# Expert-weight preparation on GpSimd: the rounded high halves come in by casting DMA, and the schedule of slot opening, gathers and adds is rearranged

A Trainium2 kernel in raw Bass, reviewed for correctness before it was run.

## The reference

~~~python
import numpy as np
import jax
import jax.numpy as jnp
def _softmax(x, axis=-1):
    return jax.nn.softmax(x, axis=axis)
def _gelu(x):
    return jax.nn.gelu(x, approximate=True)
def _silu(x):
    return jax.nn.silu(x)
def _sigmoid(x):
    return jax.nn.sigmoid(x)
def _layernorm(x, axis=-1, eps=1e-05):
    m = jnp.mean(x, axis=axis, keepdims=True)
    v = jnp.var(x, axis=axis, keepdims=True)
    return (x - m) / jnp.sqrt(v + eps)
def _scatter_add(tgt, idx, src, axis=0):
    return tgt.at[idx].add(src)
def _segment_sum(src, seg, n):
    return jax.ops.segment_sum(src, seg, n)
kernel_name = 'mk_early_fusion_d1_tok_img1024_r4_4831ce'
def setup_inputs(seed: int=0):
    np.random.seed(seed)
    _w = jnp.asarray
    def _rec_inputs():
        import jax
        import jax.numpy as jnp
        _rk = jax.random.key(seed)
        x = -0.00016672 + 0.999947 * jax.random.normal(jax.random.fold_in(_rk, 1), (16, 3, 96, 96), jnp.float32)
        txt = 0.434251 + 1.14597 * jax.random.normal(jax.random.fold_in(_rk, 2), (16, 32, 256), jnp.float32)
        return (x, txt)
    x, txt = _rec_inputs()
    def _L0_tok_setup():
        import jax, jax.numpy as jnp
        import numpy as np
        DIM = 256
        IMG = 96
        P = 16
        C = 3
        TEMP = 10000.0
        EPS = 1e-05
        PATCH_DIM = C * P * P
        HP = IMG // P
        def layernorm(x, gamma, beta):
            mu = jnp.mean(x, axis=-1, keepdims=True)
            var = jnp.var(x, axis=-1, keepdims=True)
            return (x - mu) * jax.lax.rsqrt(var + EPS) * gamma + beta
        def posemb_sincos_2d(h, w, dim, dtype):
            y, x = jnp.meshgrid(jnp.arange(h), jnp.arange(w), indexing='ij')
            omega = jnp.arange(dim // 4, dtype=jnp.float32) / (dim // 4 - 1)
            omega = 1.0 / TEMP ** omega
            y = y.reshape(-1)[:, None] * omega[None, :]
            x = x.reshape(-1)[:, None] * omega[None, :]
            pe = jnp.concatenate((jnp.sin(x), jnp.cos(x), jnp.sin(y), jnp.cos(y)), axis=1)
            return pe.astype(dtype)
        key = jax.random.key(seed)
        ks = jax.random.split(key, 8)
        B = 64
        img = jax.random.normal(ks[0], (B, C, IMG, IMG), dtype=jnp.float32)
        cls_token = jax.random.normal(ks[1], (1, 1, DIM), dtype=jnp.float32)
        cls_pos_embedding = jax.random.normal(ks[2], (1, 1, DIM), dtype=jnp.float32)
        ln1_g = jnp.ones((PATCH_DIM,), jnp.float32)
        ln1_b = jnp.zeros((PATCH_DIM,), jnp.float32)
        W = jax.random.normal(ks[3], (PATCH_DIM, DIM), dtype=jnp.float32) / np.sqrt(PATCH_DIM)
        bias = jnp.zeros((DIM,), jnp.float32)
        ln2_g = jnp.ones((DIM,), jnp.float32)
        ln2_b = jnp.zeros((DIM,), jnp.float32)
        return {'img': img, 'cls_token': cls_token, 'cls_pos_embedding': cls_pos_embedding, 'ln1_g': ln1_g, 'ln1_b': ln1_b, 'W': W, 'bias': bias, 'ln2_g': ln2_g, 'ln2_b': ln2_b}
    _L0_tok_all = _L0_tok_setup()
    _L0_tok_in = {k: v for k, v in _L0_tok_all.items() if k in ('cls_token', 'cls_pos_embedding', 'ln1_g', 'ln1_b', 'W', 'bias', 'ln2_g', 'ln2_b')}
    del _L0_tok_all
    def _L0_attn_setup():
        import jax, jax.numpy as jnp
        import numpy as np
        B, M, D = (8, 512, 256)
        def _rope_tables(m, d):
            i = jnp.arange(d // 2, dtype=jnp.float32)
            theta = jnp.power(jnp.float32(10000.0), -2.0 * (i - 1.0) / d)
            ang = jnp.arange(m, dtype=jnp.float32)[:, None] * theta[None, :]
            return (jnp.cos(ang), jnp.sin(ang))
        def _rotate(t, cos, sin):
            te, to = (t[..., 0::2], t[..., 1::2])
            re = te * cos + to * sin
            ro = -te * sin + to * cos
            return jnp.stack([re, ro], axis=-1).reshape(t.shape)
        key = jax.random.key(seed)
        kx, kq, kk, kv = jax.random.split(key, 4)
        x = jax.random.normal(kx, (B, M, D), dtype=jnp.float32)
        wq = jax.random.normal(kq, (D, D), dtype=jnp.float32) * 0.02
        wk = jax.random.normal(kk, (D, D), dtype=jnp.float32) * 0.02
        wv = jax.random.normal(kv, (D, D), dtype=jnp.float32) * 0.02
        return {'x': x, 'wq': wq, 'wk': wk, 'wv': wv}
    _L0_attn_all = _L0_attn_setup()
    _L0_attn_in = {k: v for k, v in _L0_attn_all.items() if k in ('wq', 'wk', 'wv')}
    del _L0_attn_all
    def _L0_ffn_setup():
        import jax, jax.numpy as jnp
        import numpy as np
        H, F, E_SHARED, E_ROUTED, K = (256, 1024, 1, 8, 2)
        def _expert(x, w_up, w_down):
            h = jax.nn.gelu(jnp.einsum('bsh,hf->bsf', x, w_up), approximate=False)
            return jnp.einsum('bsf,fh->bsh', h, w_down)
        key = jax.random.key(seed)
        ks = jax.random.split(key, 6)
        x = jax.random.normal(ks[0], (4, 512, H), dtype=jnp.float32)
        s = 0.02
        shared_up = jax.random.normal(ks[1], (E_SHARED, H, F), dtype=jnp.float32) * s
        shared_down = jax.random.normal(ks[2], (E_SHARED, F, H), dtype=jnp.float32) * s
        routed_up = jax.random.normal(ks[3], (E_ROUTED, H, F), dtype=jnp.float32) * s
        routed_down = jax.random.normal(ks[4], (E_ROUTED, F, H), dtype=jnp.float32) * s
        router_w = jax.random.normal(ks[5], (H, E_ROUTED), dtype=jnp.float32) * s
        return {'x': x, 'shared_up': shared_up, 'shared_down': shared_down, 'routed_up': routed_up, 'routed_down': routed_down, 'router_w': router_w}
    _L0_ffn_all = _L0_ffn_setup()
    _L0_ffn_in = {k: v for k, v in _L0_ffn_all.items() if k in ('shared_up', 'shared_down', 'routed_up', 'routed_down', 'router_w')}
    del _L0_ffn_all
    return {'x': x, 'txt': txt, 'L0_tok_cls_token': _L0_tok_in['cls_token'], 'L0_tok_cls_pos_embedding': _L0_tok_in['cls_pos_embedding'], 'L0_tok_ln1_g': _L0_tok_in['ln1_g'], 'L0_tok_ln1_b': _L0_tok_in['ln1_b'], 'L0_tok_W': _L0_tok_in['W'], 'L0_tok_bias': _L0_tok_in['bias'], 'L0_tok_ln2_g': _L0_tok_in['ln2_g'], 'L0_tok_ln2_b': _L0_tok_in['ln2_b'], 'L0_attn_wq': _L0_attn_in['wq'], 'L0_attn_wk': _L0_attn_in['wk'], 'L0_attn_wv': _L0_attn_in['wv'], 'L0_ffn_shared_up': _L0_ffn_in['shared_up'], 'L0_ffn_shared_down': _L0_ffn_in['shared_down'], 'L0_ffn_routed_up': _L0_ffn_in['routed_up'], 'L0_ffn_routed_down': _L0_ffn_in['routed_down'], 'L0_ffn_router_w': _L0_ffn_in['router_w']}
def reference(x, txt, L0_tok_cls_token, L0_tok_cls_pos_embedding, L0_tok_ln1_g, L0_tok_ln1_b, L0_tok_W, L0_tok_bias, L0_tok_ln2_g, L0_tok_ln2_b, L0_attn_wq, L0_attn_wk, L0_attn_wv, L0_ffn_shared_up, L0_ffn_shared_down, L0_ffn_routed_up, L0_ffn_routed_down, L0_ffn_router_w):
    import jax
    import jax.numpy as jnp
    def _L0_tok_ref(img, cls_token, cls_pos_embedding, ln1_g, ln1_b, W, bias, ln2_g, ln2_b):
        import jax, jax.numpy as jnp
        import numpy as np
        DIM = 256
        IMG = 96
        P = 16
        C = 3
        TEMP = 10000.0
        EPS = 1e-05
        PATCH_DIM = C * P * P
        HP = IMG // P
        def layernorm(x, gamma, beta):
            mu = jnp.mean(x, axis=-1, keepdims=True)
            var = jnp.var(x, axis=-1, keepdims=True)
            return (x - mu) * jax.lax.rsqrt(var + EPS) * gamma + beta
        def posemb_sincos_2d(h, w, dim, dtype):
            y, x = jnp.meshgrid(jnp.arange(h), jnp.arange(w), indexing='ij')
            omega = jnp.arange(dim // 4, dtype=jnp.float32) / (dim // 4 - 1)
            omega = 1.0 / TEMP ** omega
            y = y.reshape(-1)[:, None] * omega[None, :]
            x = x.reshape(-1)[:, None] * omega[None, :]
            pe = jnp.concatenate((jnp.sin(x), jnp.cos(x), jnp.sin(y), jnp.cos(y)), axis=1)
            return pe.astype(dtype)
        b = img.shape[0]
        x = img.reshape(b, C, HP, P, HP, P)
        x = jnp.transpose(x, (0, 2, 4, 3, 5, 1))
        x = x.reshape(b, HP, HP, PATCH_DIM)
        x = layernorm(x, ln1_g, ln1_b)
        x = jnp.einsum('bhwp,pd->bhwd', x, W) + bias
        x = layernorm(x, ln2_g, ln2_b)
        pe = posemb_sincos_2d(HP, HP, DIM, x.dtype)
        x = x.reshape(b, HP * HP, DIM) + pe[None]
        cls_tokens = jnp.broadcast_to(cls_token + cls_pos_embedding, (b, 1, DIM))
        return jnp.concatenate((cls_tokens, x), axis=1)
    def _L0_attn_ref(x, wq, wk, wv):
        import jax, jax.numpy as jnp
        import numpy as np
        B, M, D = (8, 512, 256)
        def _rope_tables(m, d):
            i = jnp.arange(d // 2, dtype=jnp.float32)
            theta = jnp.power(jnp.float32(10000.0), -2.0 * (i - 1.0) / d)
            ang = jnp.arange(m, dtype=jnp.float32)[:, None] * theta[None, :]
            return (jnp.cos(ang), jnp.sin(ang))
        def _rotate(t, cos, sin):
            te, to = (t[..., 0::2], t[..., 1::2])
            re = te * cos + to * sin
            ro = -te * sin + to * cos
            return jnp.stack([re, ro], axis=-1).reshape(t.shape)
        b, m, d = x.shape
        q = x @ wq.T
        k = x @ wk.T
        v = x @ wv.T
        cos, sin = _rope_tables(m, d)
        qr = _rotate(q, cos, sin)
        kr = _rotate(k, cos, sin)
        scale = 1.0 / jnp.sqrt(jnp.float32(d))
        scores = jnp.einsum('bqd,bkd->bqk', qr, kr) * scale
        attn = jax.nn.softmax(scores, axis=-1)
        return jnp.einsum('bqk,bkd->bqd', attn, v)
    def _L0_ffn_ref(x, shared_up, shared_down, routed_up, routed_down, router_w):
        import jax, jax.numpy as jnp
        import numpy as np
        H, F, E_SHARED, E_ROUTED, K = (256, 1024, 1, 8, 2)
        def _expert(x, w_up, w_down):
            h = jax.nn.gelu(jnp.einsum('bsh,hf->bsf', x, w_up), approximate=False)
            return jnp.einsum('bsf,fh->bsh', h, w_down)
        shared_out = jnp.zeros_like(x)
        for i in range(E_SHARED):
            shared_out = shared_out + _expert(x, shared_up[i], shared_down[i])
        probs = jax.nn.softmax(jnp.einsum('bsh,he->bse', x, router_w), axis=-1)
        top_k_prob, top_k_idx = jax.lax.top_k(probs, K)
        onehot = jax.nn.one_hot(top_k_idx, E_ROUTED, dtype=x.dtype)
        gates = jnp.einsum('bsk,bske->bse', top_k_prob, onehot)
        routed_out = jnp.zeros_like(x)
        for e in range(E_ROUTED):
            y = _expert(x, routed_up[e], routed_down[e])
            routed_out = routed_out + gates[..., e:e + 1] * y
        return shared_out + routed_out + x
    h = _L0_tok_ref(x, L0_tok_cls_token, L0_tok_cls_pos_embedding, L0_tok_ln1_g, L0_tok_ln1_b, L0_tok_W, L0_tok_bias, L0_tok_ln2_g, L0_tok_ln2_b)
    h = jnp.concatenate([h, txt], axis=1)
    h = h + _L0_attn_ref(_layernorm(h, axis=-1), L0_attn_wq, L0_attn_wk, L0_attn_wv)
    h = h + _L0_ffn_ref(_layernorm(h, axis=-1), L0_ffn_shared_up, L0_ffn_shared_down, L0_ffn_routed_up, L0_ffn_routed_down, L0_ffn_router_w)
    return h
_drawn_inputs = setup_inputs
def setup_inputs(seed=0):
    import zlib
    import numpy as np
    out = dict(_drawn_inputs(seed))
    spreads = {'L0_tok_ln1_g': (1.0, 0.2),
     'L0_tok_ln1_b': (0.0, 0.1),
     'L0_tok_bias': (0.0, 0.1),
     'L0_tok_ln2_g': (1.0, 0.2),
     'L0_tok_ln2_b': (0.0, 0.1)}
    factors = {'L0_attn_wq': 8.0,
     'L0_attn_wk': 8.0,
     'L0_ffn_routed_up': 4.599,
     'L0_ffn_routed_down': 4.481,
     'L0_ffn_router_w': 5.043}
    for name, (base, spread) in spreads.items():
        noise = np.random.default_rng([zlib.crc32(name.encode()), seed]).standard_normal(out[name].shape)
        drawn = base * np.exp(spread * noise) if base else spread * noise
        out[name] = jnp.asarray(drawn.astype(out[name].dtype))
    for name, factor in factors.items():
        out[name] = (out[name] * factor).astype(out[name].dtype)
    return out
~~~

## The kernel before

This version passed the check below.

Parts that the change does not touch are left out, as marked.

~~~python
from contextlib import ExitStack
import concourse.bass as bass
from concourse import mybir
F32 = mybir.dt.float32
F32R = mybir.dt.float32r
I32 = mybir.dt.int32
U32 = mybir.dt.uint32
ALU = mybir.AluOpType
ACT = mybir.ActivationFunctionType
AX = mybir.AxisListType
P = 128
NB, NPATCH, NTXT, D, F, NE = 16, 36, 32, 256, 1024, 8
SEQ = 1 + NPATCH + NTXT
T = NB * SEQ
PATCH = 768
EPS = 1e-5
KD = D // P
KF = F // P
TOK, NTOK = 96, 6
NPT = -(-NB * NPATCH // P)
TROWS = [min(P, NB * NPATCH - P * i) for i in range(NPT)]
KP = PATCH // P
GB = 4
NG = NB // GB
GT = GB * SEQ
QSCALE = 1.0 / 16.0
NT = -(-T // P)
TPAD = NT * P
ROWS = [min(P, T - P * i) for i in range(NT)]
LAG = 3
SG = 3
NSG = NT // SG
SN = SG * P
TILES = (2 * T - 1) // P + NE
CAP = -(-T // P)
RING = 4
HB = 5
EW = 2 * KD * F
UPW = KD * F
NX = NE + 1
GROUPS_OF = [-(-min(SN * (q + 1), T) // GT) for q in range(NSG)]
FREE_ROWS = 13
EMPTY_AT = 4
S_VALID, S_RANK, S_THR, S_TILE = 0, NT, NT + NE, NT + NE + CAP
S_TOK = S_TILE + TILES
S_SPARE = S_TOK + NT
S_ONE = S_SPARE + 1
NSMALL = S_ONE + NE
def fusion_layer(nc, patches, txt, cls_token, cls_pos, ln1_gb, tok_w, tok_bias, ln2_g, ln2_b,
                 wq, wk, wv, w_up, w_dn, router_w, c_mats, c_small, c_pe, c_rope, out):
    ctx = ExitStack()
    early = ExitStack()
    shared = ExitStack()
    def sb(name, shape, dt=F32, where=ctx, side="left"):
        return where.enter_context(nc.sbuf_tensor(name, shape, dt, side=side))
    def sem(name):
        return ctx.enter_context(nc.semaphore(name))
    xn_d = nc.dram_tensor("normalized_tokens", [T + P, D], F32).ap()
    base_d = nc.dram_tensor("residual_tokens", [T, D], F32).ap()
    with ctx:
# ... lines 61 to 64 left out
        half_neg = sb("half_neg", [P, NT])
        stage = sb("stage", [P, 2, UPW])
        rsm = sb("rsm", [P, 8, NT])
        rtab = sb("rtab", [P, 4, NE])
# ... lines 69 to 110 left out
        ring0 = early.enter_context(nc.sbuf_tensor("ring0", [P, 2 * EW], F32))
# ... lines 112 to 150 left out
        trs = sb("trs", [P, 2 * NPT], where=tok)
        tnb = sb("tnb", [P, NPT], where=tok)
        clsr = sb("clsr", [1, 3, D], where=tok)
        tok.close()
        hid = sb("hid", [P, HB, 2, SN], F32R, where=early)
        early.close()
        ring = sb("ring", [P, RING, 2, EW], F32R)
        hT_n = sb("hT_n", [P, 2, KD, TPAD], F32R, shared, "right")
        shared.close()
        hgT = sb("hgT", [P, 2, 2, KF, P], F32R, side="right")
        ps = ctx.enter_context(nc.psum_tensor("ps", [P, 8, 512], F32))
        patches_in = [sem(f"patches_in{i}") for i in range(NPT)]
        tok_w_in, tok_vec_in, consts_in = sem("tok_w_in"), sem("tok_vec_in"), sem("consts_in")
        attn_w_in, cls_in, router_in = sem("attn_w_in"), sem("cls_in"), sem("router_in")
        s_dve = sem("dve_chain")
        s_pool = sem("pool_chain")
        half_ready = sem("half_ready")
        t_stats, t_rstd, t_shift = sem("t_stats"), sem("t_rstd"), sem("t_shift")
        t_normed, t_tr, t_aff, t_gain = sem("t_normed"), sem("t_tr"), sem("t_aff"), sem("t_gain")
        t_mm, t_stats2, t_rstd2, t_done = sem("t_mm"), sem("t_stats2"), sem("t_rstd2"), sem("t_done")
        bias_in, pe_ready = sem("bias_in"), sem("pe_ready")
        cls_ready, first_in = sem("cls_ready"), sem("first_in")
        pe_in, rope_in, text_in = sem("pe_in"), sem("rope_in"), sem("text_in")
        img_in = [sem(f"img_in{i}") for i in range(NPT)]
        a_stats, a_rstd, a_normed, a_tr, a_hT = (sem(n) for n in ("a_stats", "a_rstd", "a_normed", "a_tr", "a_hT"))
        a_norm_in, a_low, a_whi, a_w = sem("a_norm_in"), sem("a_low"), sem("a_whi"), sem("a_w")
        a_qk, a_rope, a_v, a_vs = (sem(n) for n in ("a_qk", "a_rope", "a_v", "a_vs"))
        a_scores, a_sub, a_exp, a_pT, a_pTs = (sem(n) for n in ("a_scores", "a_sub", "a_exp", "a_pT", "a_pTs"))
        a_pv, a_h2 = sem("a_pv"), sem("a_h2")
        f_shift = sem("f_shift")
        f_stats, f_rstd, f_normed, f_base, f_tr, f_hi, f_lo = (
            sem(n) for n in ("f_stats", "f_rstd", "f_normed", "f_base", "f_tr", "f_hi", "f_lo"))
        pads, rws_ready, logits = sem("pads"), sem("rws_ready"), sem("logits")
        l_turned, l_taken = sem("l_turned"), sem("l_taken")
        r_sub, r_exp, r_mask, r_prefix, r_tiles = (
            sem(n) for n in ("r_sub", "r_exp", "r_mask", "r_prefix", "r_tiles"))
        r_told, r_table_mm, r_table = sem("r_told"), sem("r_table_mm"), sem("r_table")
        xn_out = [sem(f"xn_out{i}") for i in range(2)]
        base_kept, base_in = sem("base_kept"), [sem(f"base_in{q}") for q in range(NSG)]
        trash_in = sem("trash_in")
        rows_in = [sem(f"rows_in{i}") for i in range(4)]
        p_high = sem("p_high")
        slot_free = sem("slot_free")
        empty_row = sem("empty_row")
        w_in = [sem(f"w_in{i}") for i in range(2)]
        w_free, w_ready = sem("w_free"), sem("w_ready")
        s_up, s_act, s_lo, s_down, s_base = (sem(n) for n in ("s_up", "s_act", "s_lo", "s_down", "s_base"))
        x_in = [sem(f"x_in{i}") for i in range(2)]
        x_tr, x_hi, x_lo = sem("x_tr"), sem("x_hi"), sem("x_lo")
        e_up, e_act, e_tr, e_hi, e_lo = (sem(n) for n in ("e_up", "e_act", "e_tr", "e_hi", "e_lo"))
        ffn_done, y_ready, y_out = sem("ffn_done"), sem("y_ready"), sem("y_out")
        r_additions = sem("r_additions")
        base_out, rows_free = sem("base_out"), sem("rows_free")
        def parts_of(i):
            p, parts = P * i, []
            while p < P * i + TROWS[i]:
                n = min(NPATCH - p % NPATCH, P * i + TROWS[i] - p)
                parts.append((p // NPATCH, p % NPATCH, p - P * i, n))
                p += n
            return parts
        def flat_ps(g, c):
            bank = ((2, 3), (2, 3), (4, 5), (4, 6))[g][c]
            return ps[:, bank, 0:GT]
        LANES, TABLE, TABLE_AT = 128, 256, 15
        hidden_bank, turned_bank = 2, 0
        up_bank, down_bank = (2, 3), (0, 1, 5)
        block = ctx.enter_context(nc.Block())
        def run_steps(eng, step):
            for s in range(-1, 3):
                step(s, s % 2, first=True, x=s >= 0, tr=s >= 0)
            pairs = (TILES - 2 - 3) // 2
            with eng.Fori(0, pairs) as i:
                for c in range(2):
                    step(2 * i + (3 + c), (3 + c) % 2)
            for s in range(3 + 2 * pairs, TILES + 1):
                step(s, s % 2, x=s + 2 < TILES, up=s + 1 < TILES, tr=s < TILES)
        @block.sync
        def _(sp):
            def load_patches(i0, i1):
                for i in range(i0, i1):
                    r = TROWS[i]
                    sp.dma_start(xp[0:r, i, :], patches[P * i:P * i + r, :]).then_inc(patches_in[i], 16)
            load_patches(0, 2)
            sp.dma_start(tw[:, :, :], tok_w.rearrange("(k p) d -> p k d", p=P)).then_inc(tok_w_in, 16)
            load_patches(2, 3)
            sp.dma_start(biasr[:, :], tok_bias).then_inc(bias_in, 16)
            for n, v in enumerate((ln2_g, ln2_b)):
                sp.dma_start(vecs[:, n, :], v.partition_broadcast(P)).then_inc(tok_vec_in, 16)
            load_patches(3, NPT)
            for i in range(NPT):
                p = P * i
# ... lines 242 to 284 left out
            for g in range(2, NG):
                keep_base(g)
                sp.wait_ge(base_kept, 16 * GROUPS_OF[g - 1])
                load_base(g - 1)
            sp.dma_start(base[0:ROWS[NT - 1], NT - 1, :], base_d[P * (NT - 1):T, :]).then_inc(base_in[NSG - 1], 16)
            def store_base(q):
                i0, i1 = SG * q, min(SG * (q + 1), T // P)
                sp.wait_ge(s_base, SG * (q + 1))
                sp.dma_start(out[P * i0:P * i1, :].rearrange("(i p) d -> p i d", p=P), base[:, i0:i1, :]).then_inc(base_out, 16)
            def place_rows(t):
                sp.wait_ge(rows_in[t % 4], 16 * (t // 4 + 1))
                if t >= 2:
                    sp.wait_ge(x_tr, t - 1)
                sp.dma_start(xg[:, t % 2, :], xy_all[:, t, :]).then_inc(x_in[t % 2], 16)
            store_base(0)
            place_rows(0)
            place_rows(1)
            store_base(1)
            store_base(2)
            sp.dma_start(out[P * (NT - 1):T, :], base[0:ROWS[NT - 1], NT - 1, :]).then_inc(base_out, 16)
            for t in range(2, TILES):
                place_rows(t)
            sp.wait_ge(y_out, 16 * TILES)
        @block.gpsimd
        def _(pool):
            link_count = [0]
            def link(ins):
                link_count[0] += 1
                ins.then_inc(s_pool, 1)
                pool.wait_ge(s_pool, link_count[0])
            def load_weights(n):
                if n < 2 * NX:
                    if n >= 2:
                        pool.wait_ge(w_free, n - 1)
                    pool.dma_start(stage[:, n % 2, :], (w_up, w_dn)[n % 2][n // 2, :, :]).then_inc(w_in[n % 2], 16)
            def tiles_before(x):
                return pool.value_load(tend_int[0:1, x - 1:x], min_val=0, max_val=TILES)
            def split(x, part, c0, c1):
                pool.wait_ge(w_in[part], 16 * (x + 1))
                hi, lo = (ring[:, x % RING, v, UPW * part + c0:UPW * part + c1] for v in range(2))
                link(nc.gpsimd.tensor_scalar(hi, stage[:, part, c0:c1], 1.0, 0.0, ALU.mult, ALU.add))
                return nc.gpsimd.tensor_tensor(lo, stage[:, part, c0:c1], hi.bitcast(F32), ALU.subtract)
            def turn_done(x):
                pool.wait_ge(w_free, 2 * x + 2)
                pool.sem_inc(w_ready, 4)
            def prepare_half(x, part, c0=0, c1=UPW):
                if x > RING and part == 0 and c0 == 0:
                    pool.wait_ge(ffn_done, tiles_before(x - RING) + 1)
                    pool.sem_inc(slot_free, 1)
                elif x in (RING - 1, RING) and part == 0:
                    pool.wait_ge(ffn_done, 1)
                last = split(x, part, c0, c1)
                if c1 < UPW:
                    return
                last.then_inc(w_free, 1)
                if part == 1:
                    turn_done(x)
                load_weights(2 * x + part + 2)
            link(nc.gpsimd.memset(half_neg[:, :], -0.5))
            pool.sem_inc(half_ready, 1)
            nc.gpsimd.memset(hT_n[:, :, :, T:TPAD].bitcast(F32), 0.0).then_inc(pads, 1)
            def root(o, i, n, done):
                nc.gpsimd.tensor_tensor(o, i, half_neg[0:n, 0:o.shape[-1]], ALU.pow).then_inc(done, 1)
            def attention_root(g):
                pool.wait_ge(a_stats, g + 1)
                root(ars[:, g, :], amv[:, g, :, 1], SEQ, a_rstd)
            def tok_root(i):
                pool.wait_ge(t_stats, i + 1)
                r = TROWS[i]
                root(trs[0:r, i:i + 1], tmv[0:r, i, 1:2], r, t_rstd)
            def tok_root2(i):
                pool.wait_ge(t_stats2, i + 1)
                r, n = TROWS[i], NPT + i
                root(trs[0:r, n:n + 1], tmv[0:r, n, 1:2], r, t_rstd2)
            def flat_root(g):
                pool.wait_ge(f_stats, g + 1)
                root(rs2[:, g, :], mv2[:, g, :, 1], SEQ, f_rstd)
            PIECE = UPW // 4
            def piece(x, n):
                part, k = n // 4, n % 4
                last = split(x, part, PIECE * k, PIECE * (k + 1))
                if k == 3:
                    last.then_inc(w_free, 1)
                    if part == 1:
                        turn_done(x)
                    load_weights(2 * x + part + 2)
            tok_root(0)
            tok_root(1)
            pool.wait_ge(cls_in, 32)
            nc.gpsimd.tensor_tensor(clsr[:, 2, :], clsr[:, 0, :], clsr[:, 1, :], ALU.add).then_inc(cls_ready, 1)
            tok_root(2)
            pool.wait_ge(tok_vec_in, 32)
            pool.wait_ge(pe_in, 16 * 9)
            nc.gpsimd.tensor_tensor(pe[:, 0:NPT - 1, :], pe[:, 0:NPT - 1, :],
                                    vecs[:, 1, :].unsqueeze(1).to_broadcast([P, NPT - 1, D]), ALU.add)
            n = TROWS[NPT - 1]
            nc.gpsimd.tensor_tensor(pe[0:n, NPT - 1, :], pe[0:n, NPT - 1, :], vecs[0:n, 1, :], ALU.add).then_inc(pe_ready, 1)
            tok_root2(0)
            tok_root(3)
# ... lines 384 to 396 left out
            piece(0, 1)
            attention_root(3)
            piece(0, 2)
            piece(0, 3)
            flat_root(0)
            piece(0, 4)
            piece(0, 5)
            flat_root(1)
            piece(0, 6)
            piece(0, 7)
            pool.wait_ge(a_v, NG)
            pool.wait_ge(a_rope, NG)
            piece(1, 0)
            piece(1, 1)
            flat_root(2)
            piece(1, 2)
            piece(1, 3)
            flat_root(3)
            for n in range(4, 8):
                piece(1, n)
            def gather_rows(t0, t1):
                for t in range(t0, t1):
                    if t >= 4:
                        pool.wait_ge(rows_in[t % 4], 16 * (t // 4))
                    pool.indirect_dma_start(
                        xy_all[:, t, :], None, xn_d,
                        bass.IndirectOffsetOnAxis(ap=dest[:, t:t + 1].bitcast(U32), axis=0)).then_inc(rows_in[t % 4], 16)
            def add_rows(t0, t1):
                for t in range(t0, t1):
                    if t >= 1:
                        pool.wait_ge(y_out, pool.value_load(additions[0:1, t:t + 1], min_val=16, max_val=16 * TILES))
                        pool.sem_inc(rows_free, 1)
                    pool.wait_ge(y_ready, t + 1)
                    pool.indirect_dma_start(out, bass.IndirectOffsetOnAxis(ap=dest[:, t:t + 1].bitcast(U32), axis=0),
                                            xy_all[:, t, :], None, compute_op=ALU.add).then_inc(y_out, 16)
            pool.wait_ge(r_table, 1)
            pool.wait_ge(trash_in, 32)
            for n in range(2):
                pool.wait_ge(xn_out[n], 16 * (NG // 2))
            gather_rows(0, 6)
            load_weights(6)
            gather_rows(6, 10)
            load_weights(7)
            turn_done(2)
            gather_rows(10, FREE_ROWS)
            prepare_half(3, 0)
            prepare_half(3, 1)
            pool.wait_ge(base_out, 16 * (NSG + 1))
            pool.wait_ge(r_additions, 1)
            gather_rows(13, 15)
            prepare_half(4, 0)
            gather_rows(15, 17)
            prepare_half(4, 1)
            gather_rows(17, 19)
            add_rows(0, 1)
            prepare_half(5, 0)
            gather_rows(19, 21)
            add_rows(1, 2)
            prepare_half(5, 1)
            gather_rows(21, 23)
            add_rows(2, 3)
            prepare_half(6, 0)
            gather_rows(23, 25)
            prepare_half(6, 1)
            add_rows(3, 4)
            prepare_half(7, 0)
            add_rows(4, 5)
            prepare_half(7, 1)
            add_rows(5, 6)
            prepare_half(8, 0, 0, UPW // 2)
            add_rows(6, 8)
            prepare_half(8, 0, UPW // 2, UPW)
            add_rows(8, 10)
            prepare_half(8, 1, 0, UPW // 2)
            add_rows(10, 11)
            prepare_half(8, 1, UPW // 2, UPW)
            add_rows(11, TILES)
        @block.scalar
        def _(act):
            act.dma_start(mats[:, :, :], c_mats).then_inc(first_in, 16)
            act.dma_start(lngb[:, :, :], ln1_gb).then_inc(first_in, 16)
            act.wait_ge(half_ready, 1)
            nc.scalar.activation(warm[:, :], half_neg[:, 0:1], ACT.Identity)
            def tok_norm(i):
                act.wait_ge(t_shift, i + 1)
                r = TROWS[i]
                nc.scalar.activation(xp[0:r, i, :], xp[0:r, i, :], ACT.Identity, bias=tnb[0:r, i:i + 1],
                                     scale=trs[0:r, i:i + 1]).then_inc(t_normed, 1)
            def tok_turned(i):
                act.wait_ge(t_tr, i + 1)
                if i >= 2:
                    act.wait_ge(t_mm, i - 1)
                r = TROWS[i]
                for c in range(KP):
                    last = nc.scalar.activation(xT[:, i % 2, c, 0:r],
                                                ps[:, 2 + 4 * (i % 2) + c // 3, P * (c % 3):P * (c % 3) + r],
                                                ACT.Identity, bias=lngb[:, 1, c:c + 1], scale=lngb[:, 0, c:c + 1])
                last.then_inc(t_aff, 1)
            def attention_weights():
                act.wait_ge(attn_w_in, 48)
                nc.scalar.activation(wqk2[:, 0, :, :, :], wqk[:, :, :, :], ACT.Copy)
                nc.scalar.activation(wv2[:, 0, :, :], wvs[:, :, :], ACT.Copy).then_inc(a_whi, 1)
            def attention_norm(g):
                act.wait_ge(a_norm_in, g + 1)
                if g >= 1:
                    act.wait_ge(a_tr, g)
                for b in range(GB):
                    last = nc.scalar.activation(hn[:, b, :], h[:, GB * g + b, :], ACT.Identity,
                                                bias=anb[:, g, b:b + 1], scale=ars[:, g, b:b + 1])
                last.then_inc(a_normed, 1)
            def attention_copy(g):
                act.wait_ge(a_tr, g + 1)
                if g >= 2:
                    act.wait_ge(a_v, g - 1)
                nc.scalar.activation(hT[:, g % 2, 0, :, :], ps[:, 0:2, 0:GT], ACT.Copy).then_inc(a_hT, 1)
            def attention_values(g):
# ... lines 513 to 589 left out
            def expert_high(n):
                part, k = n // 4, n % 4
                if k == 0:
                    act.wait_ge(w_in[part], 16 * 3)
                if n == 0:
                    act.wait_ge(base_kept, 16 * NG)
                c = slice(UPW * part + 512 * k, UPW * part + 512 * (k + 1))
                nc.scalar.activation(ring[:, 2, 0, c], stage[:, part, 512 * k:512 * (k + 1)], ACT.Copy).then_inc(p_high, 1)
            shared_act(0, 2)
            flat_high(2)
# ... lines 600 to 618 left out
            def x_high(s, c, first=False):
                act.wait_ge(x_tr, s + 3)
                if not (first and s < 0):
                    act.wait_ge(e_up, 2 * s + 2)
                nc.scalar.activation(xgT[:, c, 0, :, :], ps[:, 4, 0:KD * P].rearrange("p (k t) -> p k t", k=KD),
# ... lines 624 to 626 left out
            def step(s, c, first=False, x=True, up=True, tr=True):
                if x:
                    x_high(s, c, first)
                if up:
                    if not (first and s < 1):
                        act.wait_ge(e_tr, 2 * s)
                    for half in range(2):
# ... lines 634 to 636 left out
                if tr:
                    if not (first and s < 2):
                        act.wait_ge(ffn_done, s)
                    for half in range(2):
# ... lines 641 to 646 left out
        def _(te):
            def transpose(o, i, n):
                return nc.tensor.transpose(o, i, ident[0:n, 0:n])
            def ring_place(turn):
                return nc.s_assert_within(turn % 4, 0, RING - 1,
                                          skip_runtime_bounds_check_because="eplace is made of a place in the ring")
            def tok_transposes(i):
                te.wait_ge(t_normed, i + 1)
# ... lines 655 to 685 left out
            def attention_qk(g):
                te.wait_ge(a_low, g + 1)
                if g == 0:
                    te.wait_ge(a_w, 1)
                    te.wait_ge(t_gain, NPT)
                else:
                    te.wait_ge(a_rope, g)
                for eo in (1, 0):
                    if g >= 3 and eo == 0:
                        te.wait_ge(f_lo, g - 2)
                    for w in range(2):
# ... lines 697 to 731 left out
            def flat_transposes(g):
                te.wait_ge(f_normed, g + 1)
                te.wait_ge(a_rope, min(g + 3, NG))
                if g == 1:
                    te.wait_ge(f_lo, 1)
                elif g == 3:
                    te.wait_ge(f_lo, 3)
                    te.wait_ge(a_pTs, NG)
# ... lines 740 to 743 left out
            def x_transposes(s, c, first=False):
                te.wait_ge(x_in[c], 8 * s + (32 - 8 * c))
                if not (first and s < -1):
                    te.wait_ge(x_lo, s + 2)
                for k in range(KD):
# ... lines 749 to 771 left out
            def shared_up(n0, n1):
                for n in range(n0, n1):
# ... lines 774 to 777 left out
                    split_product(ps[:, up_bank[n % 2], 0:SN],
                                  [([ring[:, 0, v, F * c + P * f:F * c + P * (f + 1)] for v in range(2)],
                                    [hT_n[:, v, c, SN * q:SN * (q + 1)] for v in range(2)]) for c in range(KD)]
                                  ).then_inc(s_up, 1)
            def shared_down(n0, n1):
                for n in range(n0, n1):
                    q, f = n // KF, n % KF
                    te.wait_ge(s_lo, n + 1)
                    if n == 0:
                        te.wait_ge(a_h2, NG)
                        te.wait_ge(f_lo, 3)
                    elif f == 0:
                        te.wait_ge(s_base, SG * q)
                    for j in range(SG):
                        a = [hid[:, n % HB, v, P * j:P * (j + 1)] for v in range(2)]
                        b = [ring[:, 0, v, UPW + D * f:UPW + D * (f + 1)] for v in range(2)]
                        for m, (x, y) in enumerate(((0, 0), (0, 1), (1, 0))):
                            last = nc.tensor.matmul(ps[:, down_bank[j], 0:D], a[x], b[y], start=f == 0 and m == 0,
                                                    stop=f == KF - 1 and m == 2)
                    last.then_inc(s_down, 1)
            def shared_steps(n0, n1):
# ... lines 799 to 803 left out
            for i in range(NPT):
                if i + 1 < NPT:
                    tok_transposes(i + 1)
                else:
                    attention_transposes(0)
                tok_product(i)
# ... lines 810 to 856 left out
            te.wait_ge(r_tiles, 1)
            first_turn = te.value_load(eplace[0:1, 0:1], min_val=4, max_val=4 * NX + RING)
            for n in range(NSG * KF - LAG, NSG * KF):
                shared_down(n, n + 1)
# ... lines 861 to 864 left out
            def step(s, c, first=False, x=True, up=True, tr=True):
                if x:
                    x_transposes(s, c, first)
                if up:
                    te.wait_ge(x_lo, s + 2)
                    if first and s == -1:
                        turn = first_turn
                    else:
                        turn = te.value_load(eplace[0:1, bass.ds(s + 1, 1)], min_val=4, max_val=4 * NX + RING)
                    te.wait_ge(w_ready, turn + 1)
                    place = ring_place(turn)
                    w = ring[:, bass.ds(place, 1), :, :].rearrange("p a v n -> p (a v) n")
                    for half in range(2):
                        if not (first and s < 0):
                            te.wait_ge(e_act, 2 * s + (1 + half))
                        split_product(ps[:, hidden_bank + half, :],
# ... lines 881 to 883 left out
                if tr:
                    if first and s == 0:
                        te.wait_ge(s_base, NT)
                    for half in range(2):
                        te.wait_ge(e_act, 2 * s + (1 + half))
                        if not (first and s < 1):
                            te.wait_ge(e_lo, 2 * s + (half - 1))
                        for k in range(4):
                            f = 4 * half + k
                            last = transpose(ps[:, turned_bank + half, P * k:P * (k + 1)], hg[:, c, P * f:P * (f + 1)], P)
                        last.then_inc(e_tr, 1)
                if not (first and s < 1):
                    te.wait_ge(e_lo, 2 * s)
                    if not (first and s < 2):
                        te.wait_ge(y_ready, s - 1)
                    turn = te.value_load(eplace[0:1, bass.ds(s - 1, 1)], min_val=4, max_val=4 * NX + RING)
                    place = ring_place(turn)
                    w = ring[:, bass.ds(place, 1), :, :].rearrange("p a v n -> p (a v) n")
                    split_product(ps[:, 5, 0:D],
                                  [([hgT[:, 1 - c, v, k, :] for v in range(2)],
                                    [w[:, v, UPW + D * k:UPW + D * (k + 1)] for v in range(2)])
                                   for k in range(KF)]).then_inc(ffn_done, 1)
            run_steps(te, step)
        @block.vector
        def _(dve):
# ... lines 909 to 927 left out
            def tok_stats2(i):
# ... lines 929 to 938 left out
                v.scalar_tensor_tensor(out=tt[0:r, i % 3, :], in0=o, scalar=tmv[0:r, n, 0:1], in1=vecs[0:r, 0, :],
                                       op0=ALU.subtract, op1=ALU.mult).then_inc(t_gain, 1)
            def tok_end(i):
                dve.wait_ge(t_rstd2, i + 1)
# ... lines 943 to 965 left out
            def attention_low(g):
                dve.wait_ge(a_hT, g + 1)
                v.tensor_tensor(hT[:, g % 2, 1, :, :], ps[:, 0:2, 0:GT], hT[:, g % 2, 0, :, :].bitcast(F32),
                                ALU.subtract).then_inc(a_low, 1)
            def attention_weights():
                dve.wait_ge(a_whi, 1)
                v.tensor_tensor(wqk2[:, 1, :, :, :], wqk[:, :, :, :], wqk2[:, 0, :, :, :].bitcast(F32), ALU.subtract)
                v.tensor_tensor(wv2[:, 1, :, :], wvs[:, :, :], wv2[:, 0, :, :].bitcast(F32),
                                ALU.subtract).then_inc(a_w, 1)
            def attention_turn(g):
                if g == 0:
                    dve.wait_ge(rope_in, 16)
                else:
                    dve.wait_ge(a_scores, g)
                dve.wait_ge(a_qk, g + 1)
# ... lines 981 to 983 left out
            def attention_rope(g):
                v.tensor_tensor(qk[:, 0, :, :], qk[:, 0, :, :], ps[:, 4:6, 0:GT], ALU.add)
                v.tensor_tensor(qk[:, 1, :, :], qk[:, 1, :, :], ps[:, 2:4, 0:GT], ALU.subtract).then_inc(a_rope, 1)
            def attention_softmax(g):
                dve.wait_ge(a_scores, g + 1)
# ... lines 989 to 1015 left out
            def flat_low(g):
                cols = slice(GT * g, GT * (g + 1))
                for c in range(KD):
                    dve.wait_ge(f_hi, KD * g + c + 1)
                    last = v.tensor_tensor(hT_n[:, 1, c, cols], flat_ps(g, c), hT_n[:, 0, c, cols].bitcast(F32), ALU.subtract)
                last.then_inc(f_lo, 1)
            tok_stats(0)
# ... lines 1023 to 1049 left out
            link(v.tensor_copy(rws[:, 0, :, :], rw[:, :, :]))
            v.tensor_tensor(rws[:, 1, :, :], rw[:, :, :], rws[:, 0, :, :].bitcast(F32), ALU.subtract).then_inc(rws_ready, 1)
            def shared_parts(n0, n1):
                for n in range(n0, n1):
                    dve.wait_ge(s_act, n + 1)
                    v.tensor_tensor(hid[:, n % HB, 1, :], ps[:, up_bank[n % 2], 0:SN], hid[:, n % HB, 0, :].bitcast(F32),
                                    ALU.subtract).then_inc(s_lo, 1)
            def shared_end(i0, i1):
                for i in range(i0, i1):
# ... lines 1059 to 1102 left out
            link(v.tensor_reduce(rsm[:, 0, :], lg, AX.X, ALU.max))
            v.tensor_tensor(n3(rout[:, 0, :]), lg, over_e(rsm[:, 0, :]), ALU.subtract).then_inc(r_sub, 1)
            dve.wait_ge(r_exp, 1)
            link(v.tensor_reduce(rsm[:, 1, :], n3(rout[:, 1, :]), AX.X, ALU.add))
# ... lines 1107 to 1137 left out
            link(v.tensor_scalar(rtab[:, 2, EMPTY_AT:], rtab[:, 2, EMPTY_AT:], unused[:, :], None, ALU.add))
            link(v.tensor_tensor(rtab[:, 3, :], rtab[:, 2, :], rtab[:, 1, :], ALU.subtract))
            link(v.tensor_scalar(rtab[:, 3, :], rtab[:, 3, :], float(P), None, ALU.mult))
            link(v.tensor_tensor(n3(rout[:, 5, :]), n3(ps[:, 6, 0:NE * NT]),
# ... lines 1142 to 1148 left out
            TO = 2 * NT
# ... lines 1150 to 1155 left out
            v.tensor_copy(in_tile[:, :, TILES - 1:], above[:, :, TILES - 1:])
            v.tensor_tensor(in_tile[:, :, 0:TILES - 1], above[:, :, 0:TILES - 1], above[:, :, 1:TILES], ALU.subtract)
            link(v.tensor_tensor(mark[:, :].rearrange("p (k n) -> p k n", k=2),
                                 token[:, :].unsqueeze(1).to_broadcast([P, 2, NT]),
                                 lane[:, :].rearrange("p (k n) -> p k n", k=2), ALU.subtract))
            v.tensor_tensor(told[:, :, 0, :], in_tile[:, :, :], mark[:, :].unsqueeze(2).to_broadcast([P, TO, TILES]), ALU.mult)
            v.tensor_tensor(told[:, :, 1, :], in_tile[:, :, :],
# ... lines 1163 to 1171 left out
            link(v.tensor_scalar(etab[:, :], etab[:, :], float(NE - 1), None, ALU.min))
            link(v.tensor_scalar(ekeep[:, 0, :], etab[0:1, :], float(RING - 1), float(-RING), ALU.is_ge, ALU.mult))
            link(v.tensor_scalar(ekeep[:, 1, :], etab[0:1, :], float(2 * RING - 1), float(-RING), ALU.is_ge, ALU.mult))
            link(v.tensor_tensor(ekeep[:, 0, :], ekeep[:, 0, :], ekeep[:, 1, :], ALU.add))
            link(v.tensor_scalar(ekeep[:, 1, :], etab[0:1, :], 5.0, 5.0, ALU.mult, ALU.add))
# ... lines 1177 to 1191 left out
            def expert_low(n):
                part, k = n // 4, n % 4
                dve.wait_ge(p_high, n + 1)
                c = slice(UPW * part + 512 * k, UPW * part + 512 * (k + 1))
                last = v.tensor_tensor(ring[:, 2, 1, c], stage[:, part, 512 * k:512 * (k + 1)],
                                       ring[:, 2, 0, c].bitcast(F32), ALU.subtract)
                if k == 3:
                    last.then_inc(w_free, 1)
            shared_parts(TABLE_AT, TABLE_AT + 1)
            for n in range(8):
                expert_low(n)
                if n < 2:
                    shared_parts(TABLE_AT + 1 + n, TABLE_AT + 2 + n)
                elif n == 2:
                    shared_end(SG, 2 * SG)
                else:
                    shared_parts(TABLE_AT + n, TABLE_AT + 1 + n)
            def x_low(s, c, first=False):
                dve.wait_ge(x_hi, s + 3)
                v.tensor_tensor(xgT[:, c, 1, :, :], ps[:, 4, 0:KD * P].rearrange("p (k t) -> p k t", k=KD),
                                xgT[:, c, 0, :, :].bitcast(F32), ALU.subtract).then_inc(x_lo, 1)
            shared_parts(3 * KF - 1, 3 * KF)
            for s in (-2, -1):
                x_low(s, s % 2, first=True)
            shared_end(2 * SG, NT)
            def step(s, c, first=False, x=True, up=True, tr=True):
                if x:
                    x_low(s, c, first)
                if tr:
                    for half in range(2):
                        dve.wait_ge(e_hi, 2 * s + (1 + half))
                        v.tensor_tensor(hgT[:, c, 1, 4 * half:4 * half + 4, :],
                                        ps[:, turned_bank + half, :].rearrange("p (k t) -> p k t", k=4),
                                        hgT[:, c, 0, 4 * half:4 * half + 4, :].bitcast(F32),
                                        ALU.subtract).then_inc(e_lo, 1)
                if not (first and s < 1):
                    dve.wait_ge(ffn_done, s + 1)
                    v.tensor_scalar(xy_all[:, bass.ds(s - 1, 1), :].rearrange("p a d -> p (a d)"), ps[:, 5, 0:D],
                                    gate[:, bass.ds(s - 1, 1)], None, ALU.mult).then_inc(y_ready, 1)
            run_steps(dve, step)
def kernel(**inputs):
# ... lines 1233 to 1257 left out
    arrays = {
# ... lines 1259 to 1261 left out
        "wq": a["attn_wq"][halves].T, "wk": a["attn_wk"][halves].T, "wv": a["attn_wv"].T,
        "w_up": up.reshape(NX, KD, P, F).transpose(0, 2, 1, 3).reshape(NX, P, UPW),
        "w_dn": down.reshape(NX, KF, P, D).transpose(0, 2, 1, 3).reshape(NX, P, UPW),
        "router_w": a["ffn_router_w"], "c_mats": mats, "c_small": small, "c_pe": pe, "c_rope": rope,
# ... lines 1266 to 1268 left out
    for name, v in arrays.items():
        data[f"in_{name}"] = np.ascontiguousarray(v)
        args[name] = nc.dram_tensor(f"in_{name}", v.shape, F32, kind="ExternalInput").ap()
    args["out"] = nc.dram_tensor("out_tokens", (T + P, D), F32, kind="ExternalOutput").ap()
# ... lines 1273 to 1276 left out
~~~

## The change

The high half of the routed experts' weights in turns 3 to 8 is no longer computed on GpSimd. A GpSimd-issued DMA casts the fp32 weights straight into the float32r ring slot, which leaves GpSimd only the subtraction for the low half. `open_slot` takes over the wait for a free slot and starts both transfers. The row gathers and adds are rearranged so that the transfers run behind other work before `prepare_half` needs them.

~~~diff
--- before.py
+++ after.py
@@ -192,8 +192,9 @@
         p_high = sem("p_high")
         slot_free = sem("slot_free")
         empty_row = sem("empty_row")
         w_in = [sem(f"w_in{i}") for i in range(2)]
+        high_in = [sem(f"high_in{i}") for i in range(2)]
         w_free, w_ready = sem("w_free"), sem("w_ready")
         s_up, s_act, s_lo, s_down, s_base = (sem(n) for n in ("s_up", "s_act", "s_lo", "s_down", "s_base"))
         x_in = [sem(f"x_in{i}") for i in range(2)]
         x_tr, x_hi, x_lo = sem("x_tr"), sem("x_hi"), sem("x_lo")
@@ -326,15 +327,22 @@
                 return nc.gpsimd.tensor_tensor(lo, stage[:, part, c0:c1], hi.bitcast(F32), ALU.subtract)
             def turn_done(x):
                 pool.wait_ge(w_free, 2 * x + 2)
                 pool.sem_inc(w_ready, 4)
-            def prepare_half(x, part, c0=0, c1=UPW):
-                if x > RING and part == 0 and c0 == 0:
+            def open_slot(x):
+                if x > RING:
                     pool.wait_ge(ffn_done, tiles_before(x - RING) + 1)
                     pool.sem_inc(slot_free, 1)
-                elif x in (RING - 1, RING) and part == 0:
+                else:
                     pool.wait_ge(ffn_done, 1)
-                last = split(x, part, c0, c1)
+                for part in range(2):
+                    pool.dma_start(ring[:, x % RING, 0, UPW * part:UPW * (part + 1)],
+                                   (w_up, w_dn)[part][x, :, :]).then_inc(high_in[part], 16)
+            def prepare_half(x, part, c0=0, c1=UPW):
+                pool.wait_ge(w_in[part], 16 * (x + 1))
+                pool.wait_ge(high_in[part], 16 * (x - RING + 2))
+                hi, lo = (ring[:, x % RING, v, UPW * part + c0:UPW * part + c1] for v in range(2))
+                last = nc.gpsimd.tensor_tensor(lo, stage[:, part, c0:c1], hi.bitcast(F32), ALU.subtract)
                 if c1 < UPW:
                     return
                 last.then_inc(w_free, 1)
                 if part == 1:
@@ -438,34 +446,39 @@
             gather_rows(6, 10)
             load_weights(7)
             turn_done(2)
             gather_rows(10, FREE_ROWS)
-            prepare_half(3, 0)
-            prepare_half(3, 1)
+            open_slot(3)
             pool.wait_ge(base_out, 16 * (NSG + 1))
             pool.wait_ge(r_additions, 1)
             gather_rows(13, 15)
+            open_slot(4)
+            prepare_half(3, 0)
+            prepare_half(3, 1)
+            gather_rows(15, 17)
             prepare_half(4, 0)
-            gather_rows(15, 17)
+            gather_rows(17, 19)
             prepare_half(4, 1)
-            gather_rows(17, 19)
             add_rows(0, 1)
-            prepare_half(5, 0)
+            open_slot(5)
             gather_rows(19, 21)
             add_rows(1, 2)
+            prepare_half(5, 0)
+            gather_rows(21, 23)
             prepare_half(5, 1)
-            gather_rows(21, 23)
             add_rows(2, 3)
+            open_slot(6)
+            gather_rows(23, 25)
             prepare_half(6, 0)
-            gather_rows(23, 25)
             prepare_half(6, 1)
-            add_rows(3, 4)
+            open_slot(7)
+            add_rows(3, 5)
             prepare_half(7, 0)
-            add_rows(4, 5)
             prepare_half(7, 1)
-            add_rows(5, 6)
+            open_slot(8)
+            add_rows(5, 7)
             prepare_half(8, 0, 0, UPW // 2)
-            add_rows(6, 8)
+            add_rows(7, 8)
             prepare_half(8, 0, UPW // 2, UPW)
             add_rows(8, 10)
             prepare_half(8, 1, 0, UPW // 2)
             add_rows(10, 11)
~~~

## The check

The check is the build for the chip, then a run in the instruction-level simulator with its race detector on. The run must end, and the outputs must be finite and agree with the reference within bounds. The ways it can end:

A. it passes
B. a data race: two accesses to the same memory (SBUF, PSUM or DRAM) that nothing orders, a PSUM bank conflict among them
C. a semaphore race: a wait that different increments can meet, or an increment or clear that is not ordered with a wait and can change what the wait sees
D. deadlock or hang: instructions wait on each other for ever, whether the build finds the cycle, the simulator stops, or the run times out
E. NaN or inf turns up in an output or on the way
F. wrong values: finite, but they differ from the reference by more than the check allows
G. a read of memory that was never written or still holds another tile's data, or an access out of bounds
H. the build refuses the kernel: no space, an operand or instruction that the hardware rules do not allow, or a check of the builder such as low-precision accumulation
I. the chip stops the program with an error

## The review, before the run

**Semaphore counts on the new transfers (least trusted).** `open_slot(x)` issues one DMA per part, each `.then_inc(high_in[part], 16)`. `prepare_half` waits for `high_in[part]` to reach `16 * (x - RING + 2)`: 16 for x=3, 32 for x=4, up to 96 for x=8. The totals match six calls of `open_slot`.

What matters is how many transfers are in flight per semaphore at each wait:

- The order is `open_slot(3)`, the `base_out` and `r_additions` waits, `gather_rows(13, 15)`, `open_slot(4)`, then `prepare_half(3, 0)`.
- Nothing between the two calls of `open_slot` waits on `high_in`. `open_slot(4)` waits only for `ffn_done` ≥ 1, which `open_slot(3)` already saw. The gathers wait on `rows_in` for rows 9 and 10.
- So at `wait_ge(high_in[0], 16)`, turn 3's and turn 4's DMAs can both be outstanding on `high_in[0]`, up to 32 increments. `high_in[1]` is in the same state.

The Trainium skill's "DMA: Bandwidth & Descriptors" says a transfer's engines finish independently and that two in-flight DMAs sharing one semaphore can meet a wait early. Eight increments from each make 16 while half of ring slot 3 is unwritten. Sharing the Pool queue does not order the completions. `tensor_tensor(lo, stage, hi)` could then read a stale `hi`.

The rest of the code avoids this. `gather_rows` waits on `rows_in[t % 4]` before it reuses that semaphore, although `xy_all[:, t, :]` is a fresh buffer. `load_weights` waits on `w_free`, so each `w_in` has one transfer outstanding. The waits on `base_kept`, `base_out` and `trash_in` ask for the full issued total.

Later turns are clean. `open_slot(5)` follows `prepare_half(4, 1)`, which waited for 32 on `high_in[1]`; `prepare_half(4, 0)` did so on `high_in[0]`. Slots 6, 7 and 8 likewise open only after both halves of the previous turn.

**Ring slot reuse.** Turn 4 overwrites slot 0, which held the shared expert, after `ffn_done` ≥ 1. Turns 5 to 8 wait for `tiles_before(x - RING) + 1`. These are the old conditions, moved before the DMA, so TensorE's reads of the old weights are ordered. The memory shared with `hid` keeps its old guard.

**Publishing to TensorE.** `turn_done(x)` still waits for `w_free` at `2 * x + 2` before adding 4 to `w_ready`. Both parts pass their `high_in` wait first, so the chain is right where the count is unambiguous.

**Stage buffers.** The low subtraction is now the only GpSimd reader of `stage` for turns 3 to 8. It increments `w_free` before `load_weights(2 * x + part + 2)` may overwrite that half. Safe.

**Deadlock.** Turns 3 and 4 are complete before `open_slot(5)` waits, and each later slot opens after the turn before it is ready. `add_rows(3, 5)` now precedes both halves of turn 7. The old code also needed tile 4's result before turn 7's second half, so the demand on TensorE is the same. `add_rows(10, 11)` still precedes the last piece of turn 8. No new cycle.

**Dtype and shape.** The source is `[128, 2048]` fp32 and the destination a `[128, 2048]` float32r slice. A casting DMA belongs on GpSimd, and this one is issued there. Ring and stage sizes do not change.

**Numerics.** `lo` is formed from the stored `hi`, so any rounding difference in the cast is compensated. If the DMA did not round at all, `lo` would be zero and some precision would go, probably within bounds.

**Uninitialised reads.** Slot 3 is written by the DMA before use only if its wait is sound, so this depends on the first point.

**y_out.** `add_rows` keeps its run-time wait values and ascending order. Only its placement moves.

The remaining doubt is whether the detector treats two DMAs of one queue as ordered. The `rows_in` discipline suggests it does not. A stale read might be reported as a data race instead, but the ambiguous wait comes before the read.

Chances: A 0.12, B 0.06, C 0.74, D 0.02, E 0.01, F 0.02, G 0.01, H 0.02, I 0.00.

Forecast: C

## The result

The version failed with a semaphore race.

~~~text
SemaphoreRace: Pool (I-419) waits for semaphore $194 high_in0 >= 16, which can be met by Pool (I-402) (incremented it to 16) and also by Pool (I-415) (incremented it to 32): on hardware the wait may pass after either.
~~~

## The repair

A later version passed the same check. Against the failing version:

~~~diff
--- before.py
+++ after.py
@@ -187,19 +187,19 @@
         r_told, r_table_mm, r_table = sem("r_told"), sem("r_table_mm"), sem("r_table")
         xn_out = [sem(f"xn_out{i}") for i in range(2)]
         base_kept, base_in = sem("base_kept"), [sem(f"base_in{q}") for q in range(NSG)]
         trash_in = sem("trash_in")
         rows_in = [sem(f"rows_in{i}") for i in range(4)]
         p_high = sem("p_high")
         slot_free = sem("slot_free")
         empty_row = sem("empty_row")
         w_in = [sem(f"w_in{i}") for i in range(2)]
-        high_in = [sem(f"high_in{i}") for i in range(2)]
+        high_in = [sem(f"high_in{i}") for i in range(4)]
         w_free, w_ready = sem("w_free"), sem("w_ready")
         s_up, s_act, s_lo, s_down, s_base = (sem(n) for n in ("s_up", "s_act", "s_lo", "s_down", "s_base"))
         x_in = [sem(f"x_in{i}") for i in range(2)]
         x_tr, x_hi, x_lo = sem("x_tr"), sem("x_hi"), sem("x_lo")
         e_up, e_act, e_tr, e_hi, e_lo = (sem(n) for n in ("e_up", "e_act", "e_tr", "e_hi", "e_lo"))
         ffn_done, y_ready, y_out = sem("ffn_done"), sem("y_ready"), sem("y_out")
         r_additions = sem("r_additions")
         base_out, rows_free = sem("base_out"), sem("rows_free")
         def parts_of(i):
@@ -330,22 +330,22 @@
                 pool.sem_inc(w_ready, 4)
             def open_slot(x):
                 if x > RING:
                     pool.wait_ge(ffn_done, tiles_before(x - RING) + 1)
                     pool.sem_inc(slot_free, 1)
                 else:
                     pool.wait_ge(ffn_done, 1)
                 for part in range(2):
                     pool.dma_start(ring[:, x % RING, 0, UPW * part:UPW * (part + 1)],
-                                   (w_up, w_dn)[part][x, :, :]).then_inc(high_in[part], 16)
+                                   (w_up, w_dn)[part][x, :, :]).then_inc(high_in[2 * (x % 2) + part], 16)
             def prepare_half(x, part, c0=0, c1=UPW):
                 pool.wait_ge(w_in[part], 16 * (x + 1))
-                pool.wait_ge(high_in[part], 16 * (x - RING + 2))
+                pool.wait_ge(high_in[2 * (x % 2) + part], 16 * ((x - RING + 1) // 2 + 1))
                 hi, lo = (ring[:, x % RING, v, UPW * part + c0:UPW * part + c1] for v in range(2))
                 last = nc.gpsimd.tensor_tensor(lo, stage[:, part, c0:c1], hi.bitcast(F32), ALU.subtract)
                 if c1 < UPW:
                     return
                 last.then_inc(w_free, 1)
                 if part == 1:
                     turn_done(x)
                 load_weights(2 * x + part + 2)
             link(nc.gpsimd.memset(half_neg[:, :], -0.5))
~~~

## Which parts matter

Each of these was run through the same check:

- only the part of the repair at lines 196 to 196 (from `high_in = [sem(f"high_in{i}") for i in range(2)]`) of the failing version: failed with a semaphore race, as before
- only the part of the repair at lines 339 to 342 (from `(w_up, w_dn)[part][x, :, :]).then_inc(high_in[part], 16)`) of the failing version: was refused by the build ("IndexError: list index out of range /   line 1286, in kernel: fusion_layer(nc, **args) /   line 309, in fusion_layer: @block.gpsimd")

## Why

**The fault.** Two casting DMAs count on one semaphore at the moment a wait asks for only the first of them. The lines are the increment in `open_slot`, `.then_inc(high_in[part], 16)`, the wait in `prepare_half`, `pool.wait_ge(high_in[part], 16 * (x - RING + 2))`, and the new order of calls.

**The arithmetic.** With `RING = 4`, the threshold for x=3 is 16 * (3 - 4 + 2) = 16, and for x=4 it is 32. The threshold 16 on `high_in[0]` occurs in one call only, `prepare_half(3, 0)`, so that call holds the wait I-419 of the message. Its value after I-402 is 16, so I-402 is the first increment, the part-0 DMA of `open_slot(3)`. I-415 takes it to 32 and is the part-0 DMA of `open_slot(4)`.

**The order on the Pool engine.**
1. `open_slot(3)` issues one DMA on `high_in[0]` and one on `high_in[1]`.
2. The `base_out` and `r_additions` waits and `gather_rows(13, 15)` follow. None of them waits on `high_in`.
3. `open_slot(4)` waits for `ffn_done` at 1, which `open_slot(3)` already required, and issues a second DMA on each semaphore.
4. `prepare_half(3, 0)` waits for 16.

By step 4 up to 32 increments can arrive, and nothing makes the first 16 all come from turn 3's DMA. The wait is meant to say that turn 3's high half has landed, but turn 4's DMA can supply part of the count, and the checker lets either DMA meet it. The first wait of `prepare_half(3, 1)` on `high_in[1]` is exposed in the same way; the tool reported only the first case.

Turns 5 to 8 do not have the fault. `open_slot(5)` comes after both halves of turn 4 waited for 32, the full total issued. Each later slot opens after both halves of the turn before it.

**The repair.** It has three lines that work together:
- `high_in` grows from two semaphores to four.
- The increment goes to `high_in[2 * (x % 2) + part]`, so turns 3, 5, 7 and turns 4, 6, 8 use different pairs.
- The wait uses the same index and the threshold `16 * ((x - RING + 1) // 2 + 1)`: 16 for x=3 and 4, 32 for x=5 and 6, 48 for x=7 and 8.

On each semaphore a new transfer is now issued only after the previous one was waited for in full. `open_slot(5)` follows the turn-3 waits, `open_slot(6)` the turn-4 waits, `open_slot(7)` the turn-5 waits and `open_slot(8)` the turn-6 waits. This cures the fault: the wait now names one transfer, and the two-deep prefetch stays.

**What the part runs show.** The larger list alone failed with the same race, because increments and waits still used indices 0 and 1. The new increment and wait alone were refused by the build with `IndexError: list index out of range`; index 2 does not exist in a list of two. Neither part passes alone; the new increment and the new wait were not run apart from each other.

Moving `open_slot(4)` below `prepare_half(3, 1)` should also remove the ambiguity by the same count, at the cost of the overlap; not run.

**Not settled.** The message reports an ambiguous wait. It does not show that a stale read happened in the run, nor what values the failing version would have produced.

## On a chip

Yes, it could do silent harm on a chip. By the Trainium skill's "DMA: Bandwidth & Descriptors", a transfer's engines finish independently, and two transfers in flight on one semaphore can pass a wait early; it records stale partitions from this in one test program. Here part of `lo` could be computed from whatever ring slot 3 held before the transfer and would then not match the `hi` that lands afterwards; how often this kernel would hit it on a chip was not run.

## The review in hindsight

The review was right in both cause and letter. The deciding step was to count issued increments against the wait at the first use: "Nothing between the two calls of `open_slot` waits on `high_in`", with 32 increments possible against a threshold of 16. It did not stop at the matching totals of six transfers per semaphore. It also cleared turns 5 to 8 with the lines that drain the count.

The doubt it left open, whether two DMAs of one queue count as ordered, is answered by the message: the checker lets either one meet the wait.

One small claim went beyond the printed code. It said that the waits on `base_kept` and `trash_in` ask for the full issued total, but no printed line increments either of them. This did not affect the forecast.

## What to carry to other kernels

When a change starts a transfer earlier, as a prefetch, recount at every wait on its semaphore how many transfers can already have been issued there, not only whether the final totals agree. While more than one transfer on a semaphore may be unfinished, a wait for less than the issued total, but for more than was already waited for, can be met early, even when all the DMAs come from one queue. Where a wait has to name one of several transfers that can be in flight at once, give each its own semaphore, and change the list, the increment, the wait's index and its threshold together.
